# A change to a kernel

A Trainium2 kernel in raw Bass. Each change is traced through the code before it is run; then its result is given, and at the end why.

## The inputs

From the reference program:

~~~python
kernel_name = 'mk_audio_tower_d1_tok_audfeat768_r4_405c2b'
~~~

The reference program's inputs, by name, type and shape:

~~~text
x: float32 [4, 1024, 192]
L0_tok_w_dw: float32 [192, 1, 7]
L0_tok_b_dw: float32 [192]
L0_tok_w_pw: float32 [192, 192, 1]
L0_tok_b_pw: float32 [192]
L0_tok_gamma: float32 [192]
L0_tok_beta: float32 [192]
L0_attn_Wq: float32 [192, 192]
L0_attn_Wk: float32 [192, 192]
L0_attn_Wv: float32 [192, 192]
L0_attn_Wo: float32 [192, 192]
L0_ffn_Wg: float32 [192, 8]
L0_ffn_bg: float32 [8]
L0_ffn_W1: float32 [8, 192, 768]
L0_ffn_b1: float32 [8, 768]
L0_ffn_W2: float32 [8, 768, 192]
L0_ffn_b2: float32 [8, 192]
L0_ffn_Wv: float32 [192]
L0_ffn_bv: float32 []
L0_ffn_Wm: float32 [192]
L0_ffn_bm: float32 []
L0_ffn_Wo: float32 [2, 192]
L0_ffn_bo: float32 [192]
L0_ffn_bk_scale: float32 []
~~~

## The kernel

This version passes the check below. Parts that the changes do not touch are left out, as marked.

~~~python
from contextlib import ExitStack
import concourse.bass as bass
from concourse import mybir
P = 128
F32 = mybir.dt.float32
I32 = mybir.dt.int32
BF16 = mybir.dt.bfloat16
ALU = mybir.AluOpType
ACT = mybir.ActivationFunctionType
AX = mybir.AxisListType.X
B, S, D = 4, 1024, 192
DC = D // 2
DL = D - 128
TAPS = 7
HALO = TAPS // 2
N = S // 2
NT = N // P
TT = B * NT
NC = D // 2 + 1
NS = D // 2 - 1
NF = NT // 2
QT = N // 4
HEADS, HD = 12, 16
QUAD = 32
# ... lines 25 to 44 stand in the diff
SLOT_TILES = TT + E - 1
EARLY = TT - NT
SURE = -(-(EARLY * P - E * (P - 1)) // P)
PASSES = (slice(0, EARLY), slice(EARLY, TT))
# ... lines 49 to 51 left out
GR = 4
SL = LCH // GR
LEVELS = CH.bit_length() - 1
# ... lines 55 to 64 left out
        self.eng, self.sem, self.count = eng, sem, 0
# ... lines 66 to 77 left out
def build(nc, t):
    with ExitStack() as ctx:
        def sb(name, shape, dt=F32):
            return ctx.enter_context(nc.sbuf_tensor(name, shape, dt))
# ... lines 82 to 95 stand in the diff
        wpw = sb("wpw", [P, 2, D])
# ... lines 97 to 106 stand in the diff
        sel = sb("sel", [P, NT, P])
        pref = sb("pref", [P, HG * HC4])
# ... lines 109 to 113 left out
        wgm = sb("wgm", [DC + 1, 2, E + 1])
        w1a = sb("w1a", [P, E * HID])
# ... lines 116 to 119 left out
        at = 2 * NF * N
        xin = w2[:, at:at + 2 * (S + 2 * HALO)].rearrange("p (c n) -> p c n", c=2)
        at += 2 * (S + 2 * HALO)
        even, odd = (w2[:, at + 2 * P * i:at + 2 * P * i + 2 * P].rearrange("p (h n) -> p h n", h=2) for i in range(2))
        at += 4 * P
        even_s, odd_s = (w2[:, at + P * i:at + P * i + P] for i in range(2))
        at += 2 * P
        assert at <= E * HC * D
        def of_parity(ap, h):
            return ap.rearrange("p (n four) -> p n four", four=4)[:, :, 2 * h:2 * h + 2]
        def in_pairs(ap):
# ... lines 131 to 147 stand in the diff
        gh = sb("gh", [P, NF, D + NC])
        y = sb("y", [P, NT, D])
# ... lines 150 to 170 stand in the diff
        h_all = sb("h_all", [P, TT, D])
        x2_all = sb("x2_all", [P, TT, ROW])
# ... lines 173 to 196 left out
        at = 2 * 2 * P
# ... lines 198 to 230 left out
        lane_q = x2T[0:B * CH, 0, 2 * P:2 * P + 4]
        mask_q = x2T[0:B * CH, 1, 0:P].rearrange("p (q l) -> p q l", q=4)
        by_q = x2T[0:B * CH, 1, P:3 * P].rearrange("p (k q l) -> p k q l", k=2, q=4)
        f_rows = xp[:].rearrange("p k l g c -> p (k l g c)")[:, 0:P]
        sums_of = [ring[0][:, 0, :], ring[0][:, 1, :], ring[1][:, 0, :], ring[1][:, 1, :],
                   att[0], att[1], att[2], misc]
        scan_tab = xn[:].rearrange("p t d -> p (t d)")[:, 0:LEVELS * P + LEVELS * 16 + B * CH + P]
        shift = [scan_tab[:, P * i:P * i + P] for i in range(LEVELS)]
        unit = [scan_tab[:, LEVELS * P + 16 * i:LEVELS * P + 16 * i + 16] for i in range(LEVELS)]
        flip = scan_tab[:, LEVELS * (P + 16):LEVELS * (P + 16) + B * CH]
# ... lines 241 to 247 stand in the diff
        own_lane = [ap[:].rearrange("p e t -> p (e t)") for ap in (incl, excl)]
        own_value = [key[:].rearrange("p t e -> p (t e)")[:, LCH * i:LCH * i + LCH] for i in range(2)]
        assert 2 * B * CH == E * TT
        v_lanes = ffn_dram[0:B * N, D:D + 1].rearrange("(c l) one -> c (l one)", l=LCH)
        sc_dram = dram("scores_linear", (B * N,))
# ... lines 253 to 259 left out
        conv_done = sem("conv_done")
# ... lines 261 to 264 left out
        gh_zeroed, gh_copied = sem("gh_zeroed"), sem("gh_copied")
        row_done = sem("token_dft_done")
# ... lines 267 to 280 stand in the diff
        s_done = sem("scores_done")
        sq_done = sem("squared")
        p_ready = sem("weights_ready")
        av_done = sem("weights_used")
        ot_copied = sem("attention_sums_copied")
        tok_done = sem("attention_by_token")
        o_ready = sem("attention_normalised")
        back_done, back_copied = sem("attention_turned_back"), sem("attention_turned_back_copied")
        wo_done = sem("attention_projected")
# ... lines 290 to 303 left out
        s_w1a, s_w1b, s_w2 = sem("w1a_loaded"), sem("w1b_loaded"), sem("w2_loaded")
# ... lines 305 to 321 left out
        feat_ready, rows_done, rows_copied = sem("features_ready"), sem("features_in_rows"), sem("feature_rows_copied")
        ft_done, out_ready = sem("feature_terms_done"), sem("output_ready")
# ... lines 324 to 330 stand in the diff
               (b1t, "b1t")]
        TILE_PAIRS = (SLOT_TILES - 1) // 2
        LAST_PAIR = TILE_PAIRS - 1
        assert SLOT_TILES % 2 == 1
        IN_DRAM = SLOT_TILES - 2
        assert SURE == 5 and SURE % 2 == 1
# ... lines 337 to 350 left out
        def store_out(eng, odd):
            for i in range(2):
                for b in range(odd, B, 2):
                    eng.wait_ge(out_ready, B * i + b + 1)
                    first = NT * b + 2 * i
                    eng.dma_start(t["out"][P * first:P * first + 2 * P, :].rearrange("(n p) d -> p n d", p=P),
                                  h_all[:, first:first + 2, :]).then_inc(s_out, 16)
        @block.sync
        def _(sp):
            def load(dst, name, s):
                sp.dma_start(dst if isinstance(dst, bass.AP) else dst[:], t[name]).then_inc(s, 16)
            def load_x(b):
                if b > 0:
                    sp.wait_ge(tap_sums_done, min(b, 2))
                    sp.wait_ge(conv_done, 2 * b)
                sp.dma_start(xin[:, 0, HALO:HALO + S], t["x"][b, 0:P, :]).then_inc(s_x, 16)
                for h in range(2):
                    first = HALO - 2 * h
                    sp.dma_start(xin[rows_of(h), 1, first:first + S], t["x"][b, P:D, :]).then_inc(s_x, 16)
            load_x(0)
            for dst, name in FRONT:
                load(dst, name, s_wf)
            for dst, name in ATTN:
                load(dst, name, s_wa)
            load_x(1)
            def front(b):
# ... lines 377 to 423 stand in the diff
            load(scan_tab, "scan_tab", s_scan)
            def load_slots(i, slot):
                sp.dma_start(xs[slot][:, 0:D], xs_dram[bass.ds(i * P, P), 0:D]).then_inc(s_xs[slot], 16)
                sp.dma_start(xs[slot][:, D:2 * P], xs_dram[bass.ds(i * P, P), P:D]).then_inc(s_xs[slot], 16)
            def load_meta(part, first, last):
                sp.dma_start(meta[:, first:last, :], xs_dram[P * first:P * last, D:ROW].rearrange(
                    "(t p) k -> p t k", p=P)).then_inc(s_meta[part], 16)
# ... lines 431 to 443 left out
            sp.wait_ge(conv_done, 2 * B)
            sp.wait_ge(pw_done, 2 * B)
            sp.dma_start(wide[:], sc_dram[None, :].to_broadcast([P, B * N])).then_inc(s_sc_in, 16)
# ... lines 447 to 455 left out
            sp.dma_start(x2T[0:B * CH, 0, 0:2 * P + 4], t["row_tab"]).then_inc(s_rows, 16)
# ... lines 457 to 471 left out
        def _(pool):
            minus_one = pool.to_reg(-1.0)
            nc.gpsimd.memset(idle[:], 0.0).then_inc(idle_zeroed, 1)
            nc.gpsimd.memset(xin[:, :, 0:HALO - 2], 0.0).then_inc(pool_step, 1)
            nc.gpsimd.memset(xin[:, 0, HALO - 2:HALO], 0.0).then_inc(pool_step, 1)
            nc.gpsimd.memset(xin[:, :, HALO + S:], 0.0).then_inc(zeroed, 1)
            nc.gpsimd.memset(va[:], 0.0).then_inc(pool_step, 1)
            pool.wait_ge(pool_step, 3)
            nc.gpsimd.memset(va[:, :, :, HD:HD + 1], 1.0).then_inc(zeroed, 1)
            def front(b):
                pass
            def project(b):
                pass
# ... lines 485 to 492 stand in the diff
            for n, tiles in enumerate(PASSES):
                pool.wait_ge(x2_ready, (B - 1, B)[n])
# ... lines 495 to 509 left out
        def _(act):
            def front(b):
# ... lines 512 to 516 left out
                nc.scalar.activation(gh[0:1, 0, D:D + NC], ring[1][0:1, 1, 0:NC], ACT.Copy).then_inc(gh_copied, 1)
                act.wait_ge(col_done, 2 * b + 2)
                nc.scalar.activation(gh[:, :, 0:D], ring[0][:, :, 0:D], ACT.Copy).then_inc(gh_copied, 1)
                act.wait_ge(row_done, b + 1)
                if b > 0:
                    act.wait_ge(xn_ready, b)
                    act.wait_ge(xt_done, 2 * b)
                nc.scalar.activation(y[:, 0:2, 0:NC], ring4[1][:, 0:2, NS:D], ACT.Copy).then_inc(a_copied, 1)
                nc.scalar.activation(xn[:, 0:2, 0:NS], ring4[1][:, 0:2, 0:NS], ACT.Copy).then_inc(a_copied, 1)
            def attend(b):
                if b == B - 1:
                    for done in range(B - 1):
                        turned(done)
# ... lines 530 to 581 stand in the diff
                act.wait_ge(pre_done, b + 1)
                nc.scalar.activation(pref[0:NT, :], misc[0:NT, 2 * P:2 * P + HG * HC4], ACT.Copy
                                     ).then_inc(pre_copied, 1)
            for dst, name in CONV:
                act.dma_start(dst[:], t[name]).then_inc(s_wc, 16)
# ... lines 587 to 589 left out
            def copy_taps(n):
                act.wait_ge(tap_sums_done, n + 1)
                nc.scalar.activation(conv_s, att[n], ACT.Identity, bias=vec2[:, 0, 1:2]).then_inc(tap_sums_copied, 1)
            copy_taps(0)
            def exponents(n):
                act.wait_ge(nd_ready, n + 1)
# ... lines 596 to 609 stand in the diff
                act.wait_ge(xst_done, i + 1)
                ahead(act, up_done, i - 1)
                nc.scalar.activation(xsT[slot][:], att[slot][:, 0:2 * P].rearrange("p (c n) -> p c n", c=2),
                                     ACT.Copy).then_inc(xst_copied, 1)
            def gelu(i, slot):
# ... lines 615 to 617 left out
                for c in range(HC):
                    nc.scalar.activation(hT[slot][:, c, :], ring[slot][:, c % 2, P * (c // 2):P * (c // 2) + P],
                                         ACT.Gelu_apprx_tanh, bias=b1_col[slot][:, c:c + 1]
                                         ).then_inc(gelu_done, 1)
            def pair(i, last=False):
# ... lines 623 to 633 left out
            with act.Fori(1, TILE_PAIRS - 1) as i:
                pair(i)
            pair(LAST_PAIR, last=True)
            store_out(act, 1)
        @block.vector
        def _(dve):
            st = Steps(dve, dve_step)
            def convolve(b, halves=(0, 1)):
                dve.wait_ge(s_x, 48 * (b + 1))
                if b == 0:
# ... lines 644 to 657 stand in the diff
                        else:
                            st.settle(but=len(chains) - 1)
                            ins = nc.vector.scalar_tensor_tensor(dst, src, w, dst, ALU.mult, ALU.add)
                        st.mark(ins)
                st.settle()
                nc.vector.tensor_scalar(nz[:, 0:1], nz[:, 0:1], 1.0, None, ALU.mult).then_inc(conv_done, len(halves))
            def layernorm(src, dst):
                for i in range(NT):
                    st.mark(nc.vector.bn_stats(stats[:, i, :], src(i)))
# ... lines 667 to 681 left out
            def pool(b):
# ... lines 683 to 687 left out
                def fold(of, low, high, h):
                    near, far = of[:, 0:P], of[:, even_n - h:even_n - h - P:-1]
                    V.tensor_tensor(low, near, far, ALU.add).then_inc(pool_done, 1)
                    V.tensor_tensor(high[:, 1 - h:], near[:, 1 - h:], far[:, 1 - h:], ALU.subtract).then_inc(pool_done, 1)
# ... lines 692 to 701 left out
            def untangle(b):
                dve.wait_ge(row_done, b + 1)
                if b > 0:
                    dve.wait_ge(xt_done, 2 * b)
                st.mark(nc.vector.tensor_copy(y[:, 2:4, 0:NC], ring4[1][:, 2:4, NS:D]))
                nc.vector.tensor_copy(xn[:, 2:4, 0:NS], ring4[1][:, 2:4, 0:NS]).then_inc(y_done, 1)
# ... lines 708 to 713 left out
            def normalise(b):
                layernorm(lambda i: y[:, i, :], lambda i: y[:, i, :])
                if b == 0:
                    dve.wait_ge(s_wa, 16 * len(ATTN))
                else:
                    dve.wait_ge(xt_done, 2 * b)
# ... lines 720 to 725 left out
                nc.vector.tensor_copy(nz[:, 0:1], xn[:, 0, 0:1]).then_inc(xn_ready, 1)
            def front(b):
                pool(b)
                if b == 0:
                    convolve(1, (0,))
# ... lines 731 to 734 left out
                normalise(b)
# ... lines 736 to 757 stand in the diff
            def attend(b):
# ... lines 759 to 764 left out
            def divide(b):
                for a in range(2):
                    dve.wait_ge(tok_done, 2 * b + a + 1)
                    st.then(nc.vector.reciprocal(rden[:, a, :], by_token[:, a, :, HD]))
                    nc.vector.tensor_tensor(attended[:, a, :, :], by_token[:, a, :, 0:HD],
                                            rden[:, a, :, None].to_broadcast([P, 2 * HEADS, HD]), ALU.mult
                                            ).then_inc(o_ready, 1)
            def add_attended(b):
                dve.wait_ge(wo_done, b + 1)
# ... lines 774 to 780 left out
            def choose(n):
# ... lines 782 to 791 left out
                V.tensor_tensor(ex[:, tiles, :], le, over(mx), ALU.subtract).then_inc(nd_ready, 1)
# ... lines 793 to 796 left out
            def place(n):
# ... lines 798 to 809 left out
                first = tile_of(excl)[:, :, 0]
# ... lines 811 to 883 left out
            for m in (xnT, x2T):
                nc.vector.memset(m[DC:DC + 1, :, :], 1.0).then_inc(ones_rows, 1)
# ... lines 886 to 894 left out
            def fetch_w1(i, slot):
                e = dve.value_load(te_i[0:1, bass.ds(i, 1)], min_val=0, max_val=E - 1)
                ahead(dve, up_done, i - 1)
                V.tensor_copy(w1_wide[slot], w1a[:, bass.ds(e * HID, HID)]).then_inc(w1_fetched, 1)
                V.tensor_copy(w1_pair[slot], w1b[:, bass.ds(e * (HID // 2), HID // 2)]).then_inc(w1_fetched, 1)
# ... lines 900 to 925 left out
            def spread(i):
                part = i - IN_DRAM
                at_lane, at_step = meta[:, i, 2:3], meta[:, i, 3:4]
                if part == 0:
                    dve.wait_ge(s_ids, 16)
                one = own_lane[part]
                st.mark(V.tensor_scalar(own_value[part], lane_ids[:, 0:LCH], at_step, None, ALU.is_equal))
                st.then(V.tensor_scalar(one, lane_ids[:, ::-1], at_lane, None, ALU.is_equal))
# ... lines 934 to 941 stand in the diff
            fetch_w1(1, 1)
# ... lines 943 to 950 left out
            for i in range(SLOT_TILES - 1):
# ... lines 952 to 959 left out
                if i == 0:
                    dve.wait_ge(st_done, 1)
                    V.tensor_copy(score_t[:], misc[0:TT, 2 * P:3 * P]).then_inc(st_copied, 1)
# ... lines 963 to 974 left out
            V.tensor_copy(mask_t[:], misc[0:TT, 384:384 + P]).then_inc(mt_copied, 1)
# ... lines 976 to 981 left out
            by_group = v2[:].rearrange("p (g l) -> p g l", g=GR)
# ... lines 983 to 992 left out
            for k in range(2):
                src = qq[:, SL + 1 - k, :, :, :]
# ... lines 995 to 1076 left out
            V.tensor_scalar(f_rows, misc[:, 0:P], onecol[:, 0:1], None, ALU.add).then_inc(rows_copied, 1)
# ... lines 1078 to 1084 left out
        def _(pe):
            def keep_clock(n, bank=att[2]):
                for _ in range(n):
                    nc.tensor.matmul(bank[:, 0:2 * P], idle[:, 0:P], idle[:], start=True, stop=True)
            def pointwise(b):
                if b > 0:
                    pe.wait_ge(gh_copied, 2 * b)
# ... lines 1092 to 1104 stand in the diff
                    last = nc.tensor.matmul(ring[0][:, h, :], wpw[rows_of(h), 1, 0:P], conv_s[rows_of(h), :],
# ... lines 1106 to 1112 stand in the diff
                last.then_inc(pw_done, 1)
            def transform(b):
                middle = ring[1][:, 1, 0:NC]
                parts = ((even, even_s, slice(0, NC)), (odd, odd_s, slice(NC, D)))
                pe.wait_ge(pool_done, 8 * b + 4)
                for i in range(NF):
                    for src, _, dst in parts:
                        nc.tensor.matmul(ring[0][:, i, dst], src[:, i, :], dft_c[:, 0, dst], start=(dst.start == 0), stop=False)
# ... lines 1121 to 1140 left out
                last.then_inc(row_done, 1)
            def project(b):
# ... lines 1143 to 1173 stand in the diff
                pe.wait_ge(v_copied, b + 1)
                for j in range(NT):
                    last = nc.tensor.matmul(misc[0:NT, 2 * P:2 * P + HG * HC4], steps[:, j, :],
                                            va[:, j, :, 0:HR], start=(j == 0), stop=(j == NT - 1))
# ... lines 1178 to 1180 left out
            def turn_attended(b):
                pe.wait_ge(pre_copied, b + 1)
                pe.wait_ge(ot_copied, HG * (b + 1))
                for i in range(NT):
                    at = HG * HC4 * (i % 2)
                    nc.tensor.matmul(att[i // 2][:, at:at + HG * HC4], sel[:, i, :], pref[:], start=True, stop=False)
                    for g in range(HG):
                        last = nc.tensor.matmul(att[i // 2][:, at + HC4 * g:at + HC4 * g + HC4],
                                                oT[:, g, P * i:P * i + P], pick[:], start=False,
# ... lines 1190 to 1246 stand in the diff
                    pe.wait_ge(t2_copied, b - 1)
                for c in range(2):
                    for i in range(NT):
                        last = nc.tensor.transpose(turn_bank(b)[0:DC, c, P * i:P * i + P],
                                                   x2_all[:, NT * b + i, DC * c:DC * c + DC], ident[:])
                last.then_inc(t2_done, 1)
            def count(n):
# ... lines 1254 to 1257 left out
                nc.tensor.matmul(misc[:, 3 * P:3 * P + w], ones[:], chosen, start=True, stop=True).then_inc(cnt_done, 1)
            def logits(b):
                for i in range(NT):
                    at = 16 * (NT * b + i)
# ... lines 1262 to 1287 left out
            pe.wait_ge(s_wa, 16 * len(ATTN))
# ... lines 1289 to 1294 left out
            for b in range(1, B):
# ... lines 1296 to 1299 left out
                if b + 1 == B:
# ... lines 1301 to 1304 left out
                    for done in range(b):
                        if done == b - 1:
                            turn(done)
                        pe.wait_ge(t2_copied, done + 1)
# ... lines 1309 to 1312 left out
            pe.wait_ge(sq_done, NU * B)
# ... lines 1314 to 1321 left out
            def turn_slots(i, slot, loads):
# ... lines 1323 to 1325 left out
                nc.tensor.transpose(att[slot][:, P:2 * P], xs[slot][:, P:2 * P], ident[:]).then_inc(xst_done, 1)
            def up(i, slot):
# ... lines 1328 to 1334 left out
                for c in range(HC):
                    rows = slice((D - P) * (c % 2), (D - P) * (c % 2 + 1))
# ... lines 1337 to 1373 left out
            nc.tensor.transpose(misc[0:TT, 2 * P:3 * P], score[:], ident[:]).then_inc(st_done, 1)
# ... lines 1375 to 1386 left out
            nc.tensor.transpose(misc[0:TT, 384:384 + P], mask[:], ident[:]).then_inc(mt_done, 1)
# ... lines 1388 to 1395 left out
            for i in range(LEVELS):
                at = (att[0], misc)[i % 2][:, 16 * i:16 * i + 16]
# ... lines 1398 to 1417 left out
            for i in range(2):
                for b in range(B):
                    rows = slice(QUAD * b, QUAD * b + QUAD)
# ... lines 1421 to 1423 left out
def layouts(inp, np):
    a = {k: np.asarray(v) for k, v in inp.items()}
    def chunked(w):
        return np.ascontiguousarray(w.reshape(2, DC, -1).transpose(1, 0, 2))
    o = {}
    def long_short(w):
        return np.ascontiguousarray(np.stack([w[:P], np.concatenate([w[P:], w[P:]])], 1))
    o["x"] = np.ascontiguousarray(a["x"].transpose(0, 2, 1))
    o["w_dw"] = long_short(a["L0_tok_w_dw"][:, 0, :])
    o["vec2"] = np.ascontiguousarray(np.stack([long_short(a["L0_tok_b_dw"]), long_short(a["L0_tok_b_pw"])], 1))
# ... lines 1434 to 1445 stand in the diff
    by_tile = lambda table: np.ascontiguousarray(table[:N // 2].astype(f).reshape(P, NF, N))
    sine = np.sin(ang)
    sine[0] = 1 - 2 * (n % 2)
    o["cos_n"], o["sin_n"] = by_tile(np.cos(ang)), by_tile(sine)
    d = np.arange(D)
    ang = 2 * np.pi * ((d[:, None] * d[None, :]) % D) / D
    o["dft_c"] = long_short(np.concatenate([np.cos(ang[:, :NC]), np.sin(ang[:, 1:NC - 1])], 1).astype(f))
    p = np.arange(P)
    o["ident"] = np.eye(P, dtype=f)
# ... lines 1455 to 1468 left out
    row = P * np.arange(TT)[None, :] + p[:, None]
# ... lines 1470 to 1498 left out
    row = QUAD * (m // CH) + 2 * (m % CH // 4)
# ... lines 1500 to 1516 left out
~~~

## The check

Each version is built for the chip and then run in the instruction-level simulator with its race detector on. The run must end, and the outputs must be finite and agree with the reference within bounds. A version can fail by a data race, a semaphore race, a deadlock, NaN or inf, wrong values, a read of memory that it has not written, or a refusal by the build. The simulator fills memory that was never written with NaN and refuses most reads of bytes that still belong to an earlier tile.

## Change 1, to the kernel above

~~~diff
--- before.py
+++ after.py
@@ -25,20 +25,17 @@
 HG = HEADS // 4
 HR = HD + 1
 HC4 = 4 * HR
-PARTS = 3
-Q_PART = ((0,), (1,), (2,), (0, 1))
-K_PART = ((0, 1), (0, 1), (0, 1), (2,))
-FOUR = len(Q_PART)
-STACK_LOADS = 2 * FOUR
-PAIRS = HEADS // 2
-def pair_units(j, g):
-    return [(j, tuple(range(4 * g + 2 * i, 4 * g + 2 * i + 2))) for i in range(2)]
-GROUPS = [pair_units(0, g) for g in range(HG)]
-for g in range(HG):
-    GROUPS += [[(j, tuple(range(4 * g, 4 * g + 4)))] for j in (3, 2)] + [pair_units(1, g)]
-UNITS = [unit for group in GROUPS for unit in group]
+PAIR = 2
+BLOCKS = (((0, 0),), ((1, 0),), ((2, 0), (3, N // 2)))
+UNITS = [(g, blocks, pair) for g in range(HG) for blocks in BLOCKS for pair in range(2)]
 NU = len(UNITS)
-LAST_OF_HEADS = [max(n for n, (j, heads) in enumerate(UNITS) if heads[0] // 4 == g) for g in range(HG)]
+PER_GROUP = NU // HG
+def unit_width(u):
+    j, at = UNITS[u][1][-1]
+    return at + N - P * j
+def unit_heads(u):
+    g, _, pair = UNITS[u]
+    return [4 * g + 2 * pair + i for i in range(PAIR)]
 E, HID = 8, 768
 HC = HID // P
 UPS = HC // 2
@@ -82,14 +79,21 @@
         def sem(name):
             return ctx.enter_context(nc.semaphore(name))
         ring = [ctx.enter_context(nc.psum_tensor(f"ring{i}", [P, 2, 512], F32)) for i in range(2)]
-        att_all = ctx.enter_context(nc.psum_tensor("att", [P, HG, 512], F32))
-        att = [att_all[:, i, :] for i in range(HG)]
-        misc = ctx.enter_context(nc.psum_tensor("misc", [P, 512], F32))
+        upper = ctx.enter_context(nc.psum_tensor("upper", [P, 4, 512], F32))
+        att_all = upper[:, 0:HG, :]
+        att = [upper[:, i, :] for i in range(HG)]
+        misc = upper[:, 3, :]
+        score_banks = [ring[0][:, :, :], ring[1][:, :, :], upper[:, 2:4, :]]
+        def score_bank(b, u):
+            return score_banks[u % (3 if b < B - 1 else 2)]
         def squares(u):
-            j, heads = UNITS[u]
-            return (prob if len(heads) == 2 else prob4)[:, u % 4, :, 0:N - P * j]
+            return prob[:, u % 4, :, 0:unit_width(u)]
         def turn_bank(b):
             return ring[b % 2]
+        def back_ring(b):
+            return ring[0 if b == B - 1 else 1]
+        def back_bank(b):
+            return back_ring(b)[:, :, :].rearrange("p c n -> p (c n)")[:, 0:N + N // 2]
         ring4 = [r[:, :, :].rearrange("p a (b n) -> p (a b) n", b=2) for r in ring]
         wdw = sb("wdw", [P, 2, TAPS])
         vec2 = sb("vec2", [P, 2, 2])
@@ -97,10 +101,9 @@
         dft_c = sb("dft_c", [P, 2, D])
         gamma = sb("gamma", [P, D])
         beta = sb("beta", [P, D])
-        wq = sb("wq", [DC, 2, D])
-        wk = sb("wk", [DC, 2, D])
-        wv = sb("wv", [DC, 2, D])
-        wo = sb("wo", [DC, 2, D])
+        wqk = sb("wqk", [P, 2, 2 * HG, P])
+        wv = sb("wv", [P, 2, D])
+        wo = sb("wo", [P, 2, D])
         ident = sb("ident", [P, P])
         tri_strict = sb("tri_strict", [P, P])
         pick = sb("pick", [P, HC4])
@@ -131,17 +134,14 @@
             return ap.rearrange("p (n two) -> p n two", two=2)
         def rows_of(h):
             return slice(DL * h, DL * h + DL)
-        w1b_area = sb("w1b", [P, E * HID])
-        w1b = w1b_area[:, 0:E * HID // 2]
-        stacks = w1b_area[:].bitcast(BF16).rearrange("p (s h n) -> p s h n", s=2, h=HEADS)
-        q_stack, k_stack = stacks[:, 0, :, :], stacks[:, 1, :, :]
+        w1b = sb("w1b", [P, E * HID // 2])
         idle = sb("idle", [P, 2 * P], BF16)
         wvrow = sb("wvrow", [P, D])
         bvcol = sb("bvcol", [P, 1])
         scale3 = sb("scale3", [P, 1])
         onecol = sb("onecol", [P, 1])
         wide = sb("wide", [P, 2 * S])
-        conv = wide[:, 0:S].rearrange("p (h n) -> p h n", h=2)
+        conv = wide[:, 0:S]
         conv_s = wide[:, S:S + N]
         pooled = sb("pooled", [P, 2, N // 2 + 1])
         pooled_s = sb("pooled_s", [P, N // 2 + 1])
@@ -150,21 +150,20 @@
         xn = sb("xn", [P, NT, D])
         xnT = sb("xnT", [DC + 1, 2, N])
         x2T = sb("x2T", [DC + 1, 2, N])
-        q_area = sb("q_area", [P, 2 * HID])
-        k_area = sb("k_area", [P, 2 * HID])
-        assert PARTS * N <= 2 * HID
-        q_parts, k_parts = ([area[0:DC, i * N:i * N + N].bitcast(BF16).rearrange("p (c n) -> p c n", c=2)
-                             for i in range(PARTS)] for area in (q_area, k_area))
-        rest = x2T[0:DC, :, :]
+        xT = sb("xT", [P, N + N // 2])
+        xT_long, xT_short = xT[:, 0:N], xT[:, N:]
+        qk = sb("qk", [P, 2 * HG, N])
+        qk_flat = qk[:].rearrange("p g n -> p (g n)")
+        q_area, k_area = (qk_flat[:, 2 * HID * i:2 * HID * i + 2 * HID] for i in range(2))
         va = sb("va", [P, NT, HEADS, QUAD])
         probs = sb("probs", [P, 4 * 2 * N])
         taps = probs[:, 0:TAPS * P].rearrange("p (k c) -> p k c", k=TAPS)
         prob = probs[:].rearrange("p (a h n) -> p a h n", a=4, h=2)
-        prob4 = probs[:].rearrange("p (a h n) -> p a h n", a=4, h=4)
         by_token = att_all[:, 0:2, 0:2 * HG * HC4].rearrange("p a (h d) -> p a h d", d=HR)
         attended = probs[:, 0:NT * D].rearrange("p (a h d) -> p a h d", a=2, d=HD)
         att_tok = probs[:, 0:NT * D].rearrange("p (t d) -> p t d", d=D)
-        att_T = probs[0:DC, S:S + 2 * N].rearrange("p (c n) -> p c n", c=2)
+        att_T = probs[:, S:S + N + N // 2]
+        att_T_long, att_T_short = att_T[:, 0:N], att_T[:, N:]
         projected = att_all[:, 0:2, 0:2 * D].rearrange("p a (i d) -> p a i d", i=2)
         oT = sb("oT", [P, HG, N])
         rden = sb("rden", [P, 2, 2 * HEADS])
@@ -241,7 +240,6 @@
         both_ways = scan_tab[0:B * CH, LEVELS * (P + 16) + B * CH:]
         def dram(name, shape, dt=F32):
             return nc.dram_tensor(name, shape, dt, kind="Internal").ap()
-        part_dram = [dram(f"{n}_parts", (PARTS, HD, HEADS, N), BF16) for n in "qk"]
         xs_dram = dram("tokens_by_expert", (SLOT_TILES * P, ROW))
         ffn_dram = dram("ffn_by_token", (B * N + SLOT_TILES * P, D + 1))
         lane_ids = cnt[:].rearrange("p e t -> p (e t)")
@@ -267,14 +265,9 @@
         a_copied = sem("cosine_part_copied")
         y_done = sem("y_done")
         xn_ready = sem("xn_ready")
-        q1_ready, q2_ready, q3_ready = sem("q_part1"), sem("q_part2"), sem("q_part3")
-        k1_ready, k2_ready, k3_ready = sem("k_part1"), sem("k_part2"), sem("k_part3")
-        q_rest, k_rest = sem("q_rest"), sem("k_rest")
-        s_part_out = [sem("q_parts_stored"), sem("k_parts_stored")]
-        s_stack = sem("stacks_loaded")
         xt_done = sem("xn_transposed")
         xt_copied = sem("xnT_copied")
-        q_done, k_done, v_done = sem("q_done"), sem("k_done"), sem("v_done")
+        qk_done, qk_copied, v_done = sem("qk_done"), sem("qk_copied"), sem("v_done")
         v_copied = sem("v_copied")
         pre_done = sem("prefix_done")
         pre_copied = sem("prefix_copied")
@@ -324,7 +317,7 @@
         block = ctx.enter_context(nc.Block())
         CONV = [(wdw, "w_dw"), (vec2, "vec2"), (ident, "ident")]
         FRONT = [(wpw, "w_pw"), (dft_c, "dft_c"), (cos_n, "cos_n"), (sin_n, "sin_n")]
-        ATTN = [(gamma, "gamma"), (beta, "beta"), (wq, "wq"), (wk, "wk"), (wv, "wv"),
+        ATTN = [(gamma, "gamma"), (beta, "beta"), (wqk, "wqk"), (wv, "wv"),
                 (wo, "wo"), (pick, "pick"), (sel, "sel"), (pref, "pref"), (steps, "steps"), (ones, "ones")]
         MOE = [(tri_strict, "tri_strict"), (rev, "rev"), (thr, "thr"), (tidx, "tidx"), (wgm, "wgm"),
                (wvrow, "wvrow"), (bvcol, "bvcol"), (onecol, "onecol"), (scale3, "scale3"), (token_row, "token_row"),
@@ -377,47 +370,21 @@
                 if 0 < b < B - 1:
                     load_x(b + 1)
             def project(b):
-                def store_parts(dram_, parts, ready, out):
-                    for i in range(PARTS):
-                        sp.wait_ge(ready[i], b + 1)
-                        if b > 0 and i == 0:
-                            sp.wait_ge(s_stack, 16 * STACK_LOADS * b)
-                        for o in range(2):
-                            sp.dma_start(dram_[i, :, 6 * o:6 * o + 6, :].rearrange("d h n -> d (h n)"),
-                                         parts[i][:, o, :]).then_inc(out, 16)
-                store_parts(part_dram[0], q_parts, (q1_ready, q2_ready, q3_ready), s_part_out[0])
-                store_parts(part_dram[1], k_parts, (k1_ready, k2_ready, k3_ready), s_part_out[1])
-                sp.wait_ge(s_part_out[0], 16 * 2 * PARTS * (b + 1))
-                if b > 0:
-                    sp.wait_ge(s_done, NU * b)
-                def load_rows(dst, dram_, parts):
-                    if len(parts) == 1:
-                        src = dram_[parts[0]].rearrange("d h n -> d (h n)")[:, None, :].to_broadcast(
-                            [HD, 2, HEADS * N])
-                    else:
-                        src = dram_[0:2].rearrange("i d h n -> d i (h n)")
-                    sp.dma_start(dst.rearrange("p h n -> p (h n)"), src).then_inc(s_stack, 16)
-                for j, parts in enumerate(Q_PART):
-                    load_rows(q_stack[j::FOUR, :, :], part_dram[0], parts)
-                sp.wait_ge(s_part_out[1], 16 * 2 * PARTS * (b + 1))
-                for j, parts in enumerate(K_PART):
-                    load_rows(k_stack[j::FOUR, :, :], part_dram[1], parts)
+                pass
             def attend(b):
                 pass
             sp.dma_start(xs_dram, t["empty_rows"]).then_inc(s_fill, 16)
             for dst, name in MOE:
                 load(dst, name, s_wm)
             sp.dma_start(w1a[:], t["w1a"]).then_inc(s_w1a, 16)
+            sp.dma_start(w1b[:], t["w1b"]).then_inc(s_w1b, 16)
             sp.wait_ge(idle_zeroed, 1)
             sp.dma_start(v_lanes, idle[0:B * CH, 0:2 * LCH].bitcast(F32),
                          allow_slow_non_contiguous=True).then_inc(s_vzero, 16)
             order(front, project, attend)
             sp.wait_ge(row_done, B)
             sp.wait_ge(conv_done, 2 * B)
-            sp.wait_ge(s_stack, 16 * STACK_LOADS * B)
             sp.dma_start(w2[:], t["w2"]).then_inc(s_w2, 16)
-            sp.wait_ge(s_done, NU * B)
-            sp.dma_start(w1b, t["w1b"]).then_inc(s_w1b, 16)
             sp.wait_ge(wo_done, B)
             sp.dma_start(b2, t["b2"].to_broadcast([P, E * D])).then_inc(s_w2, 16)
             sp.wait_ge(xt_done, 2 * B)
@@ -485,8 +452,12 @@
             def attend(b):
                 for n in range(NU):
                     pool.wait_ge(sq_done, NU * b + n + 1)
-                    diag = squares(n)[:, :, 0:P]
-                    nc.gpsimd.affine_select(diag, diag, [[0, len(UNITS[n][1])], [1, P]], ALU.is_ge, minus_one,
+                    if len(UNITS[n][1]) == 1:
+                        diag, heads = squares(n)[:, :, 0:P], [[0, PAIR]]
+                    else:
+                        diag = squares(n).rearrange("p h (k n) -> p h k n", n=P)[:, :, ::2, :]
+                        heads = [[0, PAIR], [0, 2]]
+                    nc.gpsimd.affine_select(diag, diag, heads + [[1, P]], ALU.is_ge, minus_one,
                                             base=0, channel_multiplier=-1).then_inc(p_ready, 1)
             order(front, project, attend)
             pool.wait_ge(s_fill, 16)
@@ -530,52 +501,47 @@
                 if b == 0:
                     act.wait_ge(s_wa, 16 * len(ATTN))
                 for n in range(NU):
-                    j, heads = UNITS[n]
                     act.wait_ge(s_done, NU * b + n + 1)
                     if n == 0 and b > 0:
                         act.wait_ge(wo_done, b)
                     if n >= 4 or b > 0:
                         act.wait_ge(av_done, NU * b + n - 3)
-                    bank = (ring if len(heads) == 2 else ring4)[n % 2]
-                    nc.scalar.activation(squares(n), bank[:, :, 0:N - P * j], ACT.Square,
+                    nc.scalar.activation(squares(n), score_bank(b, n)[:, :, 0:unit_width(n)], ACT.Square,
                                          bias=ones[:, 0:1], scale=0.25).then_inc(sq_done, 1)
                     if b == B - 1 and n == 3:
                         exponents(0)
-            def sums(b):
-                for g in range(HG):
-                    act.wait_ge(av_done, NU * b + LAST_OF_HEADS[g] + 1)
-                    if g == 0 and b > 0:
-                        act.wait_ge(tok_done, 2 * b)
-                    nc.scalar.activation(oT[:, g, :], att[g], ACT.Copy).then_inc(ot_copied, 1)
+                    if n > PER_GROUP and n % PER_GROUP == 3:
+                        sums(b, n // PER_GROUP - 1)
+                sums(b, HG - 1)
+            def sums(b, g):
+                act.wait_ge(av_done, NU * b + PER_GROUP * (g + 1))
+                if g == 0 and b > 0:
+                    act.wait_ge(tok_done, 2 * b)
+                nc.scalar.activation(oT[:, g, :], att[g % 2], ACT.Copy).then_inc(ot_copied, 1)
             def turned_back(b):
-                act.wait_ge(back_done, b + 1)
-                nc.scalar.activation(att_T, ring[0][0:DC, :, :], ACT.Copy).then_inc(back_copied, 1)
+                act.wait_ge(back_done, 2 * b + 2)
+                nc.scalar.activation(att_T, back_bank(b), ACT.Copy).then_inc(back_copied, 1)
             def project(b):
                 if b == 0:
                     copy_taps(1)
                 if b > 0:
                     act.wait_ge(v_done, b)
-                for c in range(2):
+                for c, part in enumerate((xT_long, xT_short)):
                     act.wait_ge(xt_done, 2 * b + c + 1)
-                    nc.scalar.activation(xnT[0:DC, c, :], ring[0][0:DC, c, :], ACT.Copy).then_inc(xt_copied, 1)
-                if b > 0:
-                    sums(b - 1)
-                for s, part, ready1, ready2, rest_ready, r, out in (
-                        (q_done, q_parts, q1_ready, q2_ready, q_rest, 1, s_part_out[0]),
-                        (k_done, k_parts, k1_ready, k2_ready, k_rest, 0, s_part_out[1])):
-                    act.wait_ge(s, b + 1)
+                    nc.scalar.activation(part, ring[0][:, c, 0:N >> c], ACT.Copy).then_inc(xt_copied, 1)
+                for r in range(HG):
+                    act.wait_ge(qk_done, HG * b + r + 1)
                     if b > 0:
-                        act.wait_ge(out, 16 * 2 * PARTS * b)
-                    nc.scalar.activation(part[0][:], ring[r][0:DC, :, :], ACT.Copy).then_inc(ready1, 1)
-                    act.wait_ge(rest_ready, b + 1)
-                    nc.scalar.activation(part[1][:], rest, ACT.Copy).then_inc(ready2, 1)
+                        act.wait_ge(s_done, NU * b)
+                    nc.scalar.activation(qk[:, 2 * r:2 * r + 2, :], ring[(r + 1) % 2][:, :, :], ACT.Copy
+                                         ).then_inc(qk_copied, 1)
                 act.wait_ge(v_done, b + 1)
                 if b == 0:
                     act.wait_ge(zeroed, 2)
                 else:
                     act.wait_ge(av_done, NU * b)
                 nc.scalar.activation(va[:, :, :, 0:HD],
-                                     ring4[1][:, :, 0:D].rearrange("p t (h d) -> p t h d", d=HD),
+                                     ring4[0][:, :, 0:D].rearrange("p t (h d) -> p t h d", d=HD),
                                      ACT.Copy).then_inc(v_copied, 1)
                 if b > 0:
                     turned_back(b - 1)
@@ -596,14 +562,11 @@
                 nc.scalar.activation(ex[:, PASSES[n], :], ex[:, PASSES[n], :], ACT.Exp).then_inc(ex_ready, 1)
             def turned(b):
                 act.wait_ge(t2_done, b + 1)
-                if b == 0:
-                    act.wait_ge(k3_ready, B)
                 if b >= 2:
                     act.wait_ge(lg_done, b - 1)
                 nc.scalar.activation((xnT, x2T)[b % 2][0:DC, :, :], turn_bank(b)[0:DC, :, :],
                                      ACT.Copy).then_inc(t2_copied, 1)
             order(front, project, attend)
-            sums(B - 1)
             turned_back(B - 1)
             turned(B - 1)
             def copy_slots(i, slot):
@@ -644,14 +607,13 @@
                     dve.wait_ge(s_wc, 16 * len(CONV))
                 if b > 0:
                     dve.wait_ge(pw_done, 2 * b)
-                long = lambda h: (xin[:, 0, :], conv[:, h, :], h, 0)
-                chains = [long(h) for h in halves]
-                if b >= 2 and 0 in halves:
-                    chains.append((xin[:, 1, :], conv_s, 0, 1))
+                first, last = S // 2 * halves[0], S // 2 * (halves[-1] + 1)
+                chains = [(0, conv[:, first:last])]
+                if b >= 2:
+                    chains.append((1, in_pairs(conv_s)))
                 for tap in range(TAPS):
-                    for src, dst, h, c in chains:
-                        dst = in_pairs(dst)
-                        src = of_parity(src[:, tap:tap + S], h)
+                    for c, dst in chains:
+                        src = xin[:, 0, tap + first:tap + last] if c == 0 else of_parity(xin[:, 1, tap:tap + S], 0)
                         w = wdw[:, c, tap:tap + 1]
                         if tap == 0:
                             ins = nc.vector.tensor_scalar(dst, src, w, vec2[:, 0, c:c + 1], ALU.mult, ALU.add)
@@ -736,22 +698,10 @@
                 if b == 0:
                     convolve(1, (1,))
                 elif b < B - 1:
-                    convolve(b + 1, (0,))
+                    convolve(b + 1)
             def project(b):
-                for src, part, ready1, rest_ready, ready2, ready3 in (
-                        (ring[1], q_parts, q1_ready, q_rest, q2_ready, q3_ready),
-                        (ring[0], k_parts, k1_ready, k_rest, k2_ready, k3_ready)):
-                    dve.wait_ge(ready1, b + 1)
-                    nc.vector.tensor_tensor(rest, src[0:DC, :, :], part[0][:], ALU.subtract
-                                            ).then_inc(rest_ready, 1)
-                    dve.wait_ge(ready2, b + 1)
-                    dve.wait_ge(rest_ready, b + 1)
-                    nc.vector.tensor_tensor(part[2][:], rest, part[1][:], ALU.subtract).then_inc(ready3, 1)
-                    dve.wait_ge(ready3, b + 1)
                 if b > 0:
                     divide(b - 1)
-                    if b < B - 1:
-                        convolve(b + 1, (1,))
                 if b == B - 1:
                     add_attended(b - 1)
                     normalise_again(b - 1)
@@ -934,8 +884,7 @@
                 st.then(V.scalar_tensor_tensor(one, lane_ids, at_lane, one, ALU.is_equal, ALU.add))
             dve.wait_ge(te_ready, 1)
             dve.wait_ge(s_w1a, 16)
-            dve.wait_ge(s_part_out[0], 16 * 2 * PARTS * B)
-            dve.wait_ge(s_part_out[1], 16 * 2 * PARTS * B)
+            dve.wait_ge(s_done, NU * B)
             divide(B - 1)
             dve.wait_ge(s_w1b, 16)
             fetch_w1(0, 0)
@@ -1092,13 +1041,11 @@
                     ahead(pe, back_copied, b - 1)
                     pe.wait_ge(y_done, b)
                     pe.wait_ge(a_copied, 2 * b)
-                if b == 1:
-                    pe.wait_ge(k_rest, 1)
-                    pe.wait_ge(v_copied, 1)
-                pe.wait_ge(conv_done, 2 * b + 1)
+                    pe.wait_ge(qk_copied, HG * b)
+                    pe.wait_ge(v_copied, b)
+                pe.wait_ge(conv_done, 2 * b + 2)
                 for h in range(2):
-                    pe.wait_ge(conv_done, 2 * b + 1 + h)
-                    nc.tensor.matmul(ring[0][:, h, :], wpw[:, 0, 0:P], conv[:, h, :], start=True, stop=False)
+                    nc.tensor.matmul(ring[0][:, h, :], wpw[:, 0, 0:P], of_parity(conv, h), start=True, stop=False)
                 if b < 2:
                     pe.wait_ge(tap_sums_copied, b + 1)
                 for h in range(2):
@@ -1106,7 +1053,7 @@
                                             start=False, stop=True)
                 last.then_inc(pw_done, 1)
                 for h in range(2):
-                    nc.tensor.matmul(ring[1][rows_of(h), 0, :], wpw[:, 0, P:D], conv[:, h, :], start=True, stop=False)
+                    nc.tensor.matmul(ring[1][rows_of(h), 0, :], wpw[:, 0, P:D], of_parity(conv, h), start=True, stop=False)
                 for h in range(2):
                     last = nc.tensor.matmul(ring[1][rows_of(h), 0, :], wpw[rows_of(h), 1, P:D], conv_s[rows_of(h), :],
                                             start=False, stop=True)
@@ -1143,31 +1090,34 @@
                 pe.wait_ge(xn_ready, b + 1)
                 if b > 0:
                     pe.wait_ge(sq_done, NU * b)
-                for c in range(2):
-                    for i in range(NT):
-                        last = nc.tensor.transpose(ring[0][0:DC, c, P * i:P * i + P],
-                                                   xn[:, i, DC * c:DC * c + DC], ident[:])
-                    last.then_inc(xt_done, 1)
+                turned_chunks(ring[0], xn, xt_done)
                 if b == 0:
                     keep_clock(10, misc)
-                for r, w, s in ((1, wq, q_done), (0, wk, k_done)):
-                    for c in range(2):
-                        if r == 1:
-                            pe.wait_ge(xt_copied, 2 * b + c + 1)
-                        for o in range(2):
-                            last = nc.tensor.matmul(ring[r][0:DC, o, :], w[:, c, DC * o:DC * o + DC],
-                                                    xnT[0:DC, c, :], start=(c == 0), stop=(c == 1))
-                    last.then_inc(s, 1)
+                for r in range(HG):
+                    out = ring[(r + 1) % 2]
+                    if r == 0:
+                        pe.wait_ge(xt_copied, 2 * b + 1)
+                    elif r == 1:
+                        pe.wait_ge(xt_copied, 2 * b + 2)
+                    else:
+                        pe.wait_ge(qk_copied, HG * b + 1)
+                    for i in range(2):
+                        nc.tensor.matmul(out[:, i, :], wqk[:, 0, 2 * r + i, :], xT_long, start=True, stop=False)
+                    if r == 0:
+                        pe.wait_ge(xt_copied, 2 * b + 2)
+                    for n in range(2):
+                        for i in range(2):
+                            h = (i + n) % 2
+                            last = nc.tensor.matmul(out[:, i, 2 * P * h:2 * P * h + 2 * P],
+                                                    wqk[rows_of(h), 1, 2 * r + i, :], xT_short[rows_of(h), :],
+                                                    start=False, stop=(n == 1))
+                    last.then_inc(qk_done, 1)
+                    if r == 1 and b > 0:
+                        turn_attended(b - 1)
+                pe.wait_ge(qk_copied, HG * b + 2)
+                by_tile([ring4[0][:, i, 0:D] for i in range(NT)], xT, wv, v_done)
                 if b > 0:
-                    turn_attended(b - 1)
-                pe.wait_ge(q_rest, b + 1)
-                for i in range(NT):
-                    for c in range(2):
-                        last = nc.tensor.matmul(ring4[1][:, i, 0:D], xnT[0:DC, c, P * i:P * i + P],
-                                                wv[:, c, :], start=(c == 0), stop=(c == 1))
-                last.then_inc(v_done, 1)
-                if b > 0:
-                    pe.wait_ge(k_rest, b + 1)
+                    pe.wait_ge(qk_copied, HG * b + 3)
                     turn_back(b - 1)
                 else:
                     keep_clock(8, misc)
@@ -1190,57 +1140,71 @@
                                                 stop=(g == HG - 1))
                     if i % 2:
                         last.then_inc(tok_done, 1)
+            def turned_chunks(out, rows, done):
+                for i in range(NT):
+                    last = nc.tensor.transpose(out[:, 0, P * i:P * i + P], rows[:, i, 0:P], ident[:])
+                last.then_inc(done, 1)
+                for i in (0, 2, 1, 3):
+                    last = nc.tensor.matmul(out[rows_of(i // 2), 1, P * (i % 2):P * (i % 2) + P], rows[:, i, P:D],
+                                            ident[:], start=True, stop=True)
+                last.then_inc(done, 1)
+            def by_tile(out, chunks, w, done):
+                for i in range(NT):
+                    nc.tensor.matmul(out[i], chunks[:, P * i:P * i + P], w[:, 0, :], start=(i % 2 == 0), stop=False)
+                for i in (0, 2, 1, 3):
+                    rows, at = rows_of(i // 2), N + P * (i % 2)
+                    last = nc.tensor.matmul(out[i], chunks[rows, at:at + P], w[rows, 1, :],
+                                            start=False, stop=(i % 2 == 1))
+                last.then_inc(done, 1)
             def turn_back(b):
-                for i in range(NT):
-                    if i % 2 == 0:
-                        pe.wait_ge(o_ready, 2 * b + i // 2 + 1)
-                    for c in range(2):
-                        last = nc.tensor.transpose(ring[0][0:DC, c, P * i:P * i + P],
-                                                   att_tok[:, i, DC * c:DC * c + DC], ident[:])
-                last.then_inc(back_done, 1)
+                pe.wait_ge(o_ready, 2 * b + 2)
+                turned_chunks(back_ring(b), att_tok, back_done)
             def output(b):
                 pe.wait_ge(back_copied, b + 1)
-                for i in range(NT):
-                    for c in range(2):
-                        last = nc.tensor.matmul(projected[:, i // 2, i % 2, :], att_T[:, c, P * i:P * i + P],
-                                                wo[:, c, :], start=(c == 0), stop=(c == 1))
-                last.then_inc(wo_done, 1)
+                by_tile([projected[:, i // 2, i % 2, :] for i in range(NT)], att_T, wo, wo_done)
             def attend(b):
-                pe.wait_ge(s_stack, 16 * STACK_LOADS * (b + 1))
+                pe.wait_ge(qk_copied, HG * (b + 1))
+                sets = 3 if b < B - 1 else 2
                 def scores(n):
-                    j, heads = UNITS[n]
-                    bank = (ring if len(heads) == 2 else ring4)[n % 2]
+                    g, blocks, _ = UNITS[n]
+                    bank = score_bank(b, n)
                     if n == 1 and b < B - 1:
                         pe.wait_ge(y_done, b + 2)
                         pe.wait_ge(a_copied, 2 * (b + 2))
-                    if n >= 2:
-                        pe.wait_ge(sq_done, NU * b + n - 1)
-                    for at, h in enumerate(heads):
-                        last = nc.tensor.matmul(bank[:, at, 0:N - P * j],
-                                                k_stack[:, h, P * j:P * j + P], q_stack[:, h, P * j:N],
-                                                start=True, stop=True)
+                    if n == 2 and sets == 3:
+                        pe.wait_ge(pre_copied, b + 1)
+                    if n >= sets:
+                        pe.wait_ge(sq_done, NU * b + n - sets + 1)
+                    for j, at in blocks:
+                        for i, head in enumerate(unit_heads(n)):
+                            rows = slice(QUAD * (head % 4), QUAD * (head % 4) + HD)
+                            last = nc.tensor.matmul(bank[:, i, at:at + N - P * j],
+                                                    qk[rows, HG + g, P * j:P * j + P], qk[rows, g, P * j:N],
+                                                    start=True, stop=True)
                     last.then_inc(s_done, 1)
                 def values(n):
-                    j, heads = UNITS[n]
+                    g, blocks, _ = UNITS[n]
                     if n == 0 and b > 0:
                         pe.wait_ge(attn_added, b)
-                    pe.wait_ge(p_ready, NU * b + n + 1)
-                    for at, h in enumerate(heads):
-                        g, q = divmod(h, 4)
-                        last = nc.tensor.matmul(att[g][QUAD * q:QUAD * q + QUAD, P * j:N],
-                                                va[:, j, h, :], squares(n)[:, at, :],
-                                                start=(j == 0), stop=(j == 1))
-                    last.then_inc(av_done, 1)
-                first = [sum(len(group) for group in GROUPS[:i]) for i in range(len(GROUPS) + 1)]
-                for n in range(NU + 2):
+                    if n == 2 * PER_GROUP:
+                        pe.wait_ge(ot_copied, HG * b + 1)
+                    pe.wait_ge(p_ready, NU * b + n + 2)
+                    for j, at in blocks:
+                        for u in (n, n + 1):
+                            for i, h in enumerate(unit_heads(u)):
+                                q = h % 4
+                                last = nc.tensor.matmul(att[g % 2][QUAD * q:QUAD * q + QUAD, P * j:N],
+                                                        va[:, j, h, :], squares(u)[:, i, at:at + N - P * j],
+                                                        start=(j == 0), stop=(j == 3))
+                    last.then_inc(av_done, 2)
+                for n in range(0, NU + 2, 2):
                     if n < NU:
                         scores(n)
+                        scores(n + 1)
                     if b == B - 1 and n == 4:
                         count(0)
-                    for i in range(len(GROUPS)):
-                        if first[i + 1] - 1 == n - 2:
-                            for u in range(first[i], first[i + 1]):
-                                values(u)
+                    if n > 0:
+                        values(n - 2)
             def turn(b):
                 pe.wait_ge(x2_ready, b + 1)
                 if b >= 2:
@@ -1434,12 +1398,13 @@
     o["w_pw"] = long_short(a["L0_tok_w_pw"][:, :, 0].T)
     o["gamma"] = np.ascontiguousarray(np.broadcast_to(a["L0_tok_gamma"], (P, D)))
     o["beta"] = np.ascontiguousarray(np.broadcast_to(a["L0_tok_beta"], (P, D)))
-    def by_dim(w):
-        return w.T.reshape(D, 2, PAIRS, HD).transpose(0, 1, 3, 2).reshape(D, D)
-    o["wq"] = chunked(by_dim(a["L0_attn_Wq"]))
-    o["wk"] = chunked(by_dim(a["L0_attn_Wk"]))
-    o["wv"] = chunked(a["L0_attn_Wv"].T)
-    o["wo"] = chunked(a["L0_attn_Wo"].T)
+    def by_group(w):
+        groups = np.zeros((D, HG, 4, QUAD), w.dtype)
+        groups[:, :, :, :HD] = w.T.reshape(D, HG, 4, HD)
+        return groups.reshape(D, HG, P)
+    o["wqk"] = long_short(np.concatenate([by_group(a["L0_attn_Wq"]), by_group(a["L0_attn_Wk"])], 1))
+    o["wv"] = long_short(a["L0_attn_Wv"].T)
+    o["wo"] = long_short(a["L0_attn_Wo"].T)
     f = np.float32
     n = np.arange(N)
     ang = 2 * np.pi * ((n[:, None] * n[None, :]) % N) / N
~~~

### Trace

1. The hunks, in order.
- Constants: `UNITS` becomes 3 groups × 3 `BLOCKS` × 2 pairs, so NU = 18 and `PER_GROUP` = 6. `unit_width` is 512, 384, 384.
- PSUM: `att` and `misc` merge into `upper` (4 banks). Three `score_banks`, the third `upper[:, 2:4]`, which is `att[2]` plus `misc`. New `back_ring` and `back_bank`.
- Weights: `wqk` [128,2,6,128]; `wv`, `wo` [128,2,192].
- `w1b` stands alone, `conv` is flat, and `xT`, `qk` are new. `q_area`/`k_area` alias `qk`. `att_T` is `probs[:, 1024:1792]`.
- The part DRAM and its semaphores go; `qk_done` and `qk_copied` come. `ATTN` shrinks.
- SP: the stores and stack loads go, and `w1b` loads early.
- Pool: `affine_select` gains a 4-D view.
- ACT: `sums` moves into `attend`; new copies in `project`; `turned` loses the `k3_ready` wait.
- DVE: `convolve` is rechained, the splits go, and a wait on `s_done` is added.
- PE: `pointwise` waits, `project`, `turned_chunks`, `by_tile`, `attend`.
- Layouts: `by_group`, `long_short`.

2. PSUM total: `ring` 2×2 banks plus `upper` 4 is 8 banks, as before. The aliases need 2×1536 = 3072 columns, and `qk` has 6×512 = 3072.

3. Shapes. Unit ((2,0),(3,256)) writes score columns 0:256 and 256:384. The pool view splits 384 into k=3, and `::2` takes k=0 and k=2, the two diagonal blocks. The operand has three free dims and the pattern has three pairs, all in SBUF. `back_bank` flattens 1024 columns and takes 768: bank 0 whole and 256 columns of bank 1, matching `xT_long`/`xT_short`. `turned_chunks` fills rows 0:64 and 64:128 at columns 0:128 and 128:256, so all 128×256 are written before the copy.

4. Values and accumulation. `by_group` pads each head to 32 columns, so head q lies at rows 32q:32q+16 of `qk[:, g]` (Q) and `qk[:, 3+g]` (K). Round r writes groups 2r and 2r+1, covering 0..5. `xT_short` rows 0:64 hold tokens 0:256 and rows 64:128 tokens 256:512; `out[:, i, 256h:]` uses `rows_of(h)`, and `long_short` duplicates the weights there. In `values`, j=0 starts each quadrant of `att[g % 2]` over all 512 columns, and j=1,2,3 accumulate. In `by_tile`, `start=(i % 2 == 0)` clears a bank once and tile i+1 overwrites disjoint columns, the idiom that the Trainium skill, "PSUM — Partial Sum Buffer", gives as valid. The arithmetic holds.

5. Do different row tiles write one bank together? The same page warns that they collide. In `scores`, heads of a pair go to `bank[:, i]`, separate banks, and in the last unit each bank keeps its own head's rows. In `by_tile` the order 0,2,1,3 sends rows 0:64 to bank 0 and rows 64:128 to bank 1 only. In the QK loop, n=0 issues (i0,h0),(i1,h1) and n=1 issues (i0,h1),(i1,h0). Bank 0 therefore receives row tile 0:64, and two matmuls later row tile 64:128, with no wait between. The passing `pointwise` does not have this shape, since its two row tiles write different banks or quadrants. Whether the intervening matmul separates them, the Trainium skill does not say. This stays a possible conflict.

6. Counts on ACT/PE within `attend`. `values(n)` adds 2 to `av_done`. ACT waits `av_done >= 18b+n-3`: n=4 needs 1, n=6 needs 3. Odd targets are passed by a single ordered increment from PE, so one instruction meets them. The PE order is scores 0,1,2,3, values 0, scores 4,5, values 2. `scores(3)` needs `sq_done` 1; `values(0)` needs `p_ready` 2; square 4 needs `values(0)`. `sums(b,0)` at n=9 needs `av_done` 6, from `values(4)`. `values(12)` waits `ot_copied >= 3b+1` before reusing `att[0]`. `sums(b,1)` at n=15 needs 12. No cycle arises.

7. Banks in `project`. Round 0 (`ring[1]`) follows `xn_ready`, after `y_done`. Round 1 (`ring[0]`) waits `xt_copied 2b+2`. Round 2 waits `qk_copied 3b+1`. V goes to `ring4[0]` after `qk_copied 3b+2`, and `turn_back(b-1)` to `ring[1]` after `3b+3`; b-1 ≤ 2 always selects `ring[1]`. The `qk` overwrite waits `s_done >= 18b`. `xT` is guarded by `v_done b`. These close.

8. `scores(0)` writes `ring[0]`, which V occupied; the prefix matmuls wait `v_copied b+1` earlier on PE. `scores(1)` writes `ring[1]`, read by `turned_back(b-1)`; `output(b-1)` waits `back_copied`, and square 0 waits `wo_done b`. The call order at lines 1289–1312 and in `order` is left out.

9. The third score bank. For b<3, units 2, 5, …, 17 write `att[2]` and `misc`. `misc` also holds the prefix sums, guarded by `pe.wait_ge(pre_copied, b + 1)` at n=2. The next prefix write follows `sq_done >= 18b` in `project`. For the last batch only two sets are used, so `count` and `logits` keep `misc` after `sq_done 54`. Who else reads `att[2]` or `misc`? `copy_taps` reads `att[0]` and `att[1]` only. `keep_clock` defaults to `att[2]`; most of its calls are left out.

10. `att[0:2]` are also `by_token` and `projected`. `turn_attended(b-1)` waits `ot_copied 3b`, which includes the last `sums`. `values(0)` waits `attn_added b`. `turn_attended` now sits at r=1; ACT's `sums(b-1, ·)` all lie in `attend(b-1)`, earlier than PE's need, and `project` already waits `sq_done 18b`.

11. DVE. `front(0)` convolves tokens 0:512 of batch 1 and then 512:1024, adding 1 each. For b=1,2 `convolve(b+1)` adds 2, so `conv_done` reaches 8. `pointwise(b)` now needs 2b+2 up front. Batch b+1's `pointwise` comes before `attend(b)`, as `y_done b+2` shows, and `convolve(b+1)` ends `front(b)` on DVE, so it is available. `convolve(2)` waits `s_x 144`, from `load_x(2)`, which needs `conv_done 4`; that is met after `front(0)`. With a single chain, `st.settle(but=0)` waits on each tap. `conv_s` uses parity 0 with the shifted rows, as before.

12. Removed waits. `k3_ready` guarded `rest`, an alias of `x2T`, now unused. `xnT[0:DC]` is written first by `turned`, and its ones row by the memset. `w2` lost `s_stack`; it aliases `xin` and the fold buffers, covered by `row_done` and `conv_done`. `w1b` has its own tensor. The `q_area`/`k_area` users on DVE follow `s_done >= 72`. The aliases of those areas lie in lines 198–230, left out. `pointwise(b)` waits `qk_copied 3b` and `v_copied b` for both rings.

13. SBUF in words per partition: `w1b` −3072; `wq`,`wk` −768; `wqk` +1536; `xT` +768; `qk` equals the two areas. The net is a shrink.

14. Weighing. No fault is certain on the printed lines. The possible ones are the two row tiles in one bank in step 5, and the operand at partition 96 with 16 rows, which the Trainium skill, "TensorE: Matmul & The Clock Gate", lists as an allowed tile start. The riskiest new access is the third score bank over `misc`, closed by `pe.wait_ge(pre_copied, b + 1)`. The forecast is a pass, with a PSUM conflict the likeliest alternative.

Verdict before the run: it passes the check (chance of passing: 62 in 100).

### Result

The version failed with a data race.

~~~text
PsumBankConflict: PSUM bank conflict (core 0): PE WRITE(ring1) and the earlier PE WRITE(ring1) both use PSUM bank 2, partitions 0-31, and nothing orders them: the earlier instruction is PE instruction #201 and engine PE is only synchronized with PE instructions through #188. PSUM collision: two Tensor Engine matmuls from different row tiles (stationary operands at SBUF partitions 0 and 64, tiling mode 64x128) write the same PSUM bank quadrant (partitions 0-127 and 0-127) without ordering. The PE array runs different row tiles of one tiling mode concurrently; on trn2 this is NRT error 1004 (PSUM_COLLISION) at 4 or more fp32 columns per matmul and silently wrong sums at 1-2 columns.
Prior Instruction I-3656 :  PE Matmult wait:S[xnT_copied]>=2 out=[dt.float32@ring1_set:[[1024, 128], [1, 256]]] in=[dt.float32@xT_set+512:[[768, 64], [1, 256]], dt.float32@wqk_set+768:[[1536, 64], [1, 128]]] start_tensor_calc=False stop_tensor_calc=False tile_size=(64, 128) tile_position=(0, 0) 
Current Instruction I-3658 :  PE Matmult out=[dt.float32@ring1_set+256:[[1024, 128], [1, 256]]] in=[dt.float32@xT_set+49664:[[768, 64], [1, 256]], dt.float32@wqk_set+99072:[[1536, 64], [1, 128]]] start_tensor_calc=False stop_tensor_calc=True tile_size=(64, 128) tile_position=(64, 0) 
~~~

## Trying a fix

Step 5 found it: in round 0 the n=0 matmul (i0,h0) is I-3656 and the n=1 matmul (i0,h1) I-3658, row tiles 0 and 64, both into ring1 bank 2. A PE completion wait between the two n passes, in every round, supplies the order.

~~~diff
--- before.py
+++ after.py
@@ -269,4 +269,5 @@
         xt_copied = sem("xnT_copied")
         qk_done, qk_copied, v_done = sem("qk_done"), sem("qk_copied"), sem("v_done")
+        qk_half = sem("qk_half_done")
         v_copied = sem("v_copied")
         pre_done = sem("prefix_done")
@@ -1107,4 +1108,7 @@
                         pe.wait_ge(xt_copied, 2 * b + 2)
                     for n in range(2):
+                        if n == 1:
+                            last.then_inc(qk_half, 1)
+                            pe.wait_ge(qk_half, HG * b + r + 1)
                         for i in range(2):
                             h = (i + n) % 2
~~~

The last n=0 matmul raises qk_half once per round, so the target HG * b + r + 1 is reached by work already issued and cannot deadlock. Matmuls complete in program order, so the count covers both row tiles before n=1 writes either bank. by_tile and scores keep each row tile in its own bank or wait for a copy. One more semaphore replaces some that were removed. The main risk is a later fault that the early stop hid. Chance of passing: 70 in 100.

The patched version passed the check.

The run confirms that the wait on `qk_half` between the two passes orders the row tiles, and that no hidden fault stops the simulated run; the patched version was not run on a chip. The patch cures the fault and keeps the whole change. It gives up any overlap of the two passes: in each round, both matmuls of n=0 end before either of n=1 starts.

## Why change 1 failed

The rule, from the Trainium skill, "PSUM — Partial Sum Buffer": matmuls from different row tiles must not write one bank in the same 32-partition quadrant at the same time, disjoint columns included, and software has to keep them apart. Queue order does not.

The loop is new. Before the change each Q and K matmul read all of `xnT[0:DC, c, :]`, so it had no second row tile.

On trn2 such an overlap at 256 columns gives error 1004; this sequence on a chip is not run.

The trace in hindsight. Step 5 found the exact pair but left it open, on the thought that the intervening matmul might separate the two. The PSUM page that it cites answers this: synchronisation between row tiles is up to software. The TensorE page that step 14 cites shows row tiles starting about 4 ns apart and overlapping, so in-order start and end give no separation. The printed loop has no wait between its four short matmuls from r=1 on, nor in round 0, and its one increment, `last.then_inc(qk_done, 1)`, follows them all.

Step 14, "No fault is certain on the printed lines", is therefore false: the ordering is missing on every schedule, and the forecast should have been a failure by a data race. The same step ranked the third score bank over `misc` as the riskiest new access, yet those lines, and the 16-row operand at partition 96 in `scores`, stand unchanged in the patched version, which passed.

To carry over. When a change splits a contraction over row tiles (here, operands starting at partitions 0 and 64), list the bank and quadrants each matmul writes. Two row tiles of one tiling mode on one bank and quadrant with no completion wait or explicit drain that orders them are a conflict, even with disjoint columns or another matmul issued in between.
